# A change to a kernel

A Trainium2 kernel in raw Bass. Each change is traced through the code before it is run; then its result is given, and at the end why.

## The inputs

From the reference program:

~~~python
kernel_name = 'mk_gnn_preln_d1_gnn_r8_ce48a6'
_drawn_inputs = setup_inputs
def setup_inputs(seed: int=0):
    np.random.seed(seed)
    _w = jnp.asarray
    def _rec_inputs():
        import jax
        import jax.numpy as jnp
        _gk = jax.random.key(seed)
        x = -0.000202 + 1 * jax.random.normal(jax.random.fold_in(_gk, 1), (12500, 128), jnp.float32)
        src = jax.random.randint(jax.random.fold_in(_gk, 2), (400000,), 0, 12500, jnp.int32)
        dst = jax.random.randint(jax.random.fold_in(_gk, 3), (400000,), 0, 12500, jnp.int32)
        _o = jnp.argsort(dst, stable=True)
        src = src[_o]
        dst = dst[_o]
        edge_attr_32 = 0.000196303 + 1.00016 * jax.random.normal(jax.random.fold_in(_gk, 11), (400000, 32), jnp.float32)
        return (x, src, dst, edge_attr_32)
    x, src, dst, edge_attr_32 = _rec_inputs()
    def _L0_gnn_setup():
        import jax, jax.numpy as jnp
        import numpy as np
        N, E = (6250, 100000)
        ND, ED, OD = (128, 32, 128)
        key = jax.random.key(seed)
        ks = jax.random.split(key, 12)
        inp = {'x': jax.random.normal(ks[0], (N, ND), dtype=jnp.float32), 'ei': jax.random.randint(ks[1], (2, E), 0, N, dtype=jnp.int64), 'ea': jax.random.normal(ks[2], (E, ED), dtype=jnp.float32), 'w1': jax.random.normal(ks[3], (2 * ND + ED, OD), dtype=jnp.float32) / np.sqrt(2 * ND + ED), 'b1': jnp.zeros((OD,), dtype=jnp.float32), 'w2': jax.random.normal(ks[4], (OD, OD), dtype=jnp.float32) / np.sqrt(OD), 'b2': jnp.zeros((OD,), dtype=jnp.float32), 'w_ih': jax.random.normal(ks[5], (OD, 3 * ND), dtype=jnp.float32) / np.sqrt(OD), 'b_ih': jnp.zeros((3 * ND,), dtype=jnp.float32), 'w_hh': jax.random.normal(ks[6], (ND, 3 * ND), dtype=jnp.float32) / np.sqrt(ND), 'b_hh': jnp.zeros((3 * ND,), dtype=jnp.float32)}
        return inp
    _L0_gnn_all = _L0_gnn_setup()
    _L0_gnn_in = {k: v for k, v in _L0_gnn_all.items() if k in ('w1', 'b1', 'w2', 'b2', 'w_ih', 'b_ih', 'w_hh', 'b_hh')}
    del _L0_gnn_all
    return {'x': x, 'src': src, 'dst': dst, 'edge_attr_32': edge_attr_32, 'L0_gnn_w1': _L0_gnn_in['w1'], 'L0_gnn_b1': _L0_gnn_in['b1'], 'L0_gnn_w2': _L0_gnn_in['w2'], 'L0_gnn_b2': _L0_gnn_in['b2'], 'L0_gnn_w_ih': _L0_gnn_in['w_ih'], 'L0_gnn_b_ih': _L0_gnn_in['b_ih'], 'L0_gnn_w_hh': _L0_gnn_in['w_hh'], 'L0_gnn_b_hh': _L0_gnn_in['b_hh']}
def setup_inputs(seed=0):
    import zlib
    import numpy as np
    out = dict(_drawn_inputs(seed))
    spreads = {'L0_gnn_b1': (0.0, 0.1),
     'L0_gnn_b2': (0.0, 0.1),
     'L0_gnn_b_ih': (0.0, 0.766),
     'L0_gnn_b_hh': (0.0, 0.8)}
    factors = {}
    for name, (base, spread) in spreads.items():
        noise = np.random.default_rng([zlib.crc32(name.encode()), seed]).standard_normal(out[name].shape)
        drawn = base * np.exp(spread * noise) if base else spread * noise
        out[name] = jnp.asarray(drawn.astype(out[name].dtype))
    for name, factor in factors.items():
        out[name] = (out[name] * factor).astype(out[name].dtype)
    return out
~~~

## The kernel

This version passes the check below. Parts that the changes do not touch are left out, as marked.

~~~python
from contextlib import ExitStack
import concourse.bass as bass
from concourse import mybir
ALU = mybir.AluOpType
ACT = mybir.ActivationFunctionType
AX = mybir.AxisListType
F32 = mybir.dt.float32
I32 = mybir.dt.int32
P = 128
EPS = 1e-05
N = 12500
NT = -(-N // P)
NPAD = NT * P
NB = 7
LOADS_AHEAD = 4
DST_PARTS = LOADS_AHEAD + 1
N_ZERO_DVE = N // 3
POOL_FROM = 2
ACT_FROM = 6
BATCHES = NT // NB
TAIL = N - (NT - 1) * P
assert BATCHES % 2 == 0 and BATCHES * NB == NT
E = 400000
T = 5
G = 5
GE = T * P
GROUPS = E // GE
CHUNKS = GROUPS // G
TILES = GROUPS * T
assert CHUNKS * G * GE == E
ED = 32
WB = P - ED
W = WB - 1
BMAX = N - W
IOTA_PARTS = 5
assert W % IOTA_PARTS == 0
FN = N // CHUNKS
assert FN * CHUNKS == N
# ... lines 39 to 41 left out
NSETS = len(SETS)
SET_OF = {s: k for k, members in enumerate(SETS) for s in members}
STARTS = {members[0]: k for k, members in enumerate(SETS)}
ENDS = {members[-1]: k for k, members in enumerate(SETS)}
# ... lines 46 to 55 stand in the diff
    base_i_dram = nc.dram_tensor("base_i_dram", [CHUNKS, NSETS], I32, kind="Internal").ap()
    q_rows = nc.dram_tensor("q_rows", [NPAD, D], F32, kind="Internal").ap()
    sum_rows = nc.dram_tensor("sum_rows", [NPAD, ROW], F32, kind="Internal").ap()
    with ExitStack() as ctx:
        def sb(name, shape, dt=F32):
            return ctx.enter_context(nc.sbuf_tensor(name, shape, dt))
        def sem(name):
            return ctx.enter_context(nc.semaphore(name))
        def sems(name, n):
            return [sem(f"{name}{i}") for i in range(n)]
        acc = sb("acc", [P, NPAD])
        xt = acc[:, :].rearrange("p (n f) -> p n f", f=D)
        hT = sb("hT", [P, NPAD])
        low = sb("low", [P, NPAD])
        deg = low[0:1, :]
        SW = NB * D
        stage = [low[:, k * SW:(k + 1) * SW].rearrange("p (n f) -> p n f", f=D) for k in range(2)]
        at = 2 * SW
        dst_nat = low[0:CHUNKS, at:at + G * GE].bitcast(I32)
        at += G * GE
        w1_src = low[:, at:at + D]
        at += D
        w2_sb = low[:, at:at + D]
        at += D
        w2T = low[:, at:at + D]
        at += D
        wih_sb = low[:, at:at + GATES]
        at += GATES
        xn = [low[:, at + k * NB * D:at + (k + 1) * NB * D] for k in range(2)]
        at += 2 * NB * D
        hT_batch = [low[:, at + k * NB * D:at + (k + 1) * NB * D] for k in range(2)]
        at += 2 * NB * D
# ... lines 88 to 93 stand in the diff
        onehot = sb("onehot", [P, G, T, WB])
        base_bc = onehot[:, :, :, :].rearrange("p g t w -> p (g t w)")[:, 0:CHUNKS * NSETS]
        lhs = sb("lhs", [P, 1 + max(LHS_PLACE), T, PGAP])
        dst_row = sb("dst_row", [WB, 1 + max(DST_PLACE), GE], I32)
        node_at = sb("node_at", [P, CHUNKS * NSETS])
        iota_p = sb("iota_p", [P, 1])
# ... lines 100 to 105 stand in the diff
        iota_w = sb("iota_w", [P, IOTA_PARTS, W // IOTA_PARTS + 1])
        w2ih = sb("w2ih", [P, GATES])
        whh_sb = sb("whh_sb", [P, GATES])
        b2_col = sb("b2_col", [P, 1])
# ... lines 110 to 124 left out
        base_n = sb("base_n", [P, NSETS], I32)
# ... lines 126 to 128 left out
        flag_i = sb("flag_i", [1, 1], I32)
# ... lines 130 to 134 left out
        last_rz = rows[:, 0, :, :].rearrange("p t f -> p (t f)")[:, 0:2 * LN].rearrange("p (g n) -> p g n", g=2)
        last_cand = rows[:, 0, :, :].rearrange("p t f -> p (t f)")[:, 2 * LN:3 * LN]
        last_upd = rows[:, 1, 0:2, :].rearrange("p t f -> p (t f)")[:, 0:LN]
        last_x = rows[0:FN, 1, 2:2 + LAG, :]
        last_out = rows[0:FN, 2, 0:LAG, :]
        g_src, g_dst, g_out_idx = (idx[:, 0, k:k + 1] for k in range(3))
        g_p, g_q = rows[:, 0, 0, :], rows[:, 0, 1, :]
        g_sum, g_new = (rows[:, k, 0:2, :].rearrange("p t f -> p (t f)")[:, 0:ROW] for k in (1, 2))
        g_bc, g_eq, g_dup = (rows[:, 3, k, :] for k in range(3))
        g_earlier = rows[:, 4, 0, :]
        g_zero = rows[:, 4, 1:3, :].rearrange("p t f -> p (t f)")[:, 0:ROW]
        g_b1, g_one = rhs[0:1, 0, :], lhs[0:1, 0, 0, 0:P]
        g_cols = sb("g_cols", [P, 4])
        g_dstf, g_count, g_isdup, g_outf = (g_cols[:, k:k + 1] for k in range(4))
        ps = ctx.enter_context(nc.psum_tensor("ps", [P, 4096], F32))
        pre_ps = [ps[:, 1024 + k * 1024:1024 + k * 1024 + GE] for k in range(2)]
        seg_ps = ps[:, 3072:3072 + 2 * W]
        g_dst_ps = ps[:, 0:P]
        gate_ps = ps[:, 3584:3584 + 4 * FN].rearrange("p (g n) -> p g n", g=4)
# ... lines 154 to 159 stand in the diff
        p_ps = [ps[:, 2048 + k * 1024:2048 + k * 1024 + NB * D] for k in range(2)]
        setup_ps = ps[:, 0:512]
        violT_ps = ps[0:1, 4096 - P:4096 - P + CHUNKS]
        w1_in, weights_in, bias_in, dst_in, dstn_in = (sem(n) for n in ("w1_in", "weights_in", "bias_in", "dst_in", "dstn_in"))
        ident_zeroed, consts_ready, ranges_ready, viol_ready, violT_ready, flag_ready = (sem(n) for n in (
            "ident_zeroed", "consts_ready", "ranges_ready", "viol_ready", "violT_ready", "flag_ready"))
        base_stored, base_bc_in, base_i_in, eps_set, dve_chain = (sem(n) for n in ("base_stored", "base_bc_in", "base_i_in", "eps_set", "dve_chain"))
        w2T_ready, w2T_copied, w2ih_ready, w2ih_copied = (sem(n) for n in ("w2T_ready", "w2T_copied", "w2ih_ready", "w2ih_copied"))
        pad_zeroed, x_tail_in = sem("pad_zeroed"), sem("x_tail_in")
# ... lines 169 to 171 left out
        scaled, xn_dve_ready, xn_pool_ready, xn_act_ready, xT_ready, hT_ready, hT_kept = (sems(n, 2) for n in (
            "scaled", "xn_dve_ready", "xn_pool_ready", "xn_act_ready", "xT_ready", "hT_ready", "hT_kept"))
        p_ready, p_copied, p_stored = (sems(n, 2) for n in ("p_ready", "p_copied", "p_stored"))
        dst_rel_ready, ones_set, acc_zeroed, deg_zeroed = (sem(n) for n in ("dst_rel_ready", "ones_set", "acc_zeroed", "deg_zeroed"))
        idx_in, ea_in, dst_row_in, rows_in = (sems(n, G) for n in ("idx_in", "ea_in", "dst_row_in", "rows_in"))
        onehot_ready, lhs_ready, pre_ready = (sems(n, G) for n in ("onehot_ready", "lhs_ready", "pre_ready"))
        summed, message_ready, seg_ready = (sems(n, G) for n in ("summed", "message_ready", "seg_ready"))
        h_win_ready, q_ready, rhs_ready, acc_added = (sems(n, NSETS) for n in ("h_win_ready", "q_ready", "rhs_ready", "acc_added"))
# ... lines 180 to 185 stand in the diff
        g_gathered = sems("g_gathered", 3)
        g_bc_ready, g_bcT_ready, g_pre_ready, g_summed, g_message_ready, g_seg_ready, g_new_ready = (sem(n) for n in (
            "g_bc_ready", "g_bcT_ready", "g_pre_ready", "g_summed", "g_message_ready", "g_seg_ready", "g_new_ready"))
        g_sums_in, g_sumsT_ready, g_sumsT_kept = (sem(n) for n in ("g_sums_in", "g_sumsT_ready", "g_sumsT_kept"))
        block = ctx.enter_context(nc.Block())
        def wait(eng, s, value):
            if not (isinstance(value, int) and value <= 0):
                eng.wait_ge(s, value)
        def before(c, s, back):
            c2, s2 = (c, s - back) if s >= back else (c - 1, s - back + G)
            return None if isinstance(c, int) and c2 < 0 else (c2, s2)
        def holder(c, s, place):
            return before(c, s, next(b for b in range(1, G + 1) if place[(s - b) % G] == place[s]))
        def set_before(c, k):
            c2, k2 = (c, k - 1) if k else (c - 1, NSETS - 1)
            return None if isinstance(c, int) and c2 < 0 else (c2, k2)
        def over_chunks(eng, body, first=0):
            for c in range(first, LAG + 2):
# ... lines 204 to 206 left out
        def finishing(c):
            known = isinstance(c, int)
# ... lines 209 to 213 left out
        def choose(eng, fast, general):
            eng.wait_ge(flag_ready, 1)
            misfit = eng.value_load(flag_i[0:1, 0:1], min_val=0, max_val=1)
# ... lines 217 to 221 left out
        def _(sp):
            def load_x(k, par):
                xv = x[0:(NT - 1) * P, :].rearrange("(n p) f -> p n f", p=P)
                sp.dma_start(xt[:, bass.ds(k * NB, NB), :], xv[:, bass.ds(k * NB, NB), :]).then_inc(x_in[par], 16)
            pv = p_rows.rearrange("(n p) f -> p n f", p=P)
            def store(i, par):
                sp.wait_ge(p_copied[par], i + 1)
                sp.dma_start(pv[:, bass.ds((i * 2 + par) * NB, NB), :], stage[par]).then_inc(p_stored[par], 16)
# ... lines 230 to 234 left out
            sp.dma_start(w1_src, w1[0:D, :]).then_inc(w1_in, 16)
# ... lines 236 to 239 left out
            sp.dma_start(xt[0:TAIL, NT - 1, :], x[(NT - 1) * P:N, :]).then_inc(x_tail_in, 16)
            sp.dma_start(rhs[WB:P, :, :], w1[2 * D:2 * D + ED, :].unsqueeze(1).to_broadcast([ED, NSETS, D])).then_inc(weights_in, 16)
            sp.dma_start(rhs[W:WB, :, :], b1.unsqueeze(0).unsqueeze(0).to_broadcast([1, NSETS, D])).then_inc(weights_in, 16)
            sp.dma_start(w1_dst[:], w1[D:2 * D, :]).then_inc(weights_in, 16)
            sp.dma_start(w2_sb, w2).then_inc(weights_in, 16)
# ... lines 245 to 250 stand in the diff
                    load_next(i + LOADS_AHEAD, par)
                    store(i, par)
            i = turns - 1
            load_next(i + LOADS_AHEAD, 0)
            store(i, 0)
            k = BATCHES - 1
            sp.wait_ge(x_in[1], k // 2 * 16)
            xv = x[0:(NT - 1) * P, :].rearrange("(n p) f -> p n f", p=P)
# ... lines 259 to 265 stand in the diff
            part = GROUPS * T // DST_PARTS
            assert part * DST_PARTS == GROUPS * T
            def load_dst(k):
                sp.dma_start(dst_int[:, bass.ds(k * part, part)], dst_cols[:, bass.ds(k * part, part)]).then_inc(dst_in, 16)
            load_dst(0)
            with sp.Fori(turns, BATCHES // 2) as i:
# ... lines 272 to 274 left out
            def load_group(c, s):
                if not (isinstance(c, int) and c == 0):
                    load_indices(c, s)
                user = holder(c, s, LHS_PLACE)
                if user:
                    wait(sp, pre_ready[user[1]], user[0] + 1)
                sp.dma_start(lhs[WB:P, LHS_PLACE[s], :, 0:P],
                             ea_t[:, bass.ds(c * (G * GE) + s * GE, GE)].rearrange("f (t p) -> f t p", t=T)).then_inc(ea_in[s], 16)
                user = holder(c, s, DST_PLACE)
                if user:
                    wait(sp, lhs_ready[user[1]], user[0] + 1)
                sp.dma_start(dst_row[:, DST_PLACE[s], :],
                             dst_rows[bass.ds(c, 1), s * GE:(s + 1) * GE].to_broadcast([WB, GE])).then_inc(dst_row_in[s], 16)
            def chunk(c):
                for s in range(G):
                    load_group(c, s)
                if isinstance(c, int) and c == 0:
                    sp.wait_ge(acc_zeroed, 2)
                    for par in range(2):
# ... lines 294 to 302 stand in the diff
                    sp.dma_start(q_rows[bass.ds(j * P, P), :], g_q).then_inc(g_q_stored, 16)
                with sp.Fori(0, TILES) as t:
                    sp.wait_ge(g_scattered, t * 16 + 16)
                    sp.dma_start(g_src, src_tiles[bass.ds(t, 1), :].rearrange("o p -> p o")).then_inc(g_src_in, 16)
                    sp.dma_start(g_dst, dst_tiles[bass.ds(t, 1), :].rearrange("o p -> p o")).then_inc(g_dst_in, 16)
                    sp.dma_start(lhs[WB:P, 0, 0, 0:P], ea_t[:, bass.ds(t * P, P)]).then_inc(g_ea_in, 16)
                sp.wait_ge(g_scattered, TILES * 16 + 16)
                def load_sums(j):
                    wait(sp, g_sumsT_ready, j)
                    sp.dma_start(g_sum, sum_rows[bass.ds(j * P, P), :]).then_inc(g_sums_in, 16)
# ... lines 313 to 317 left out
        def _(pool):
# ... lines 319 to 327 left out
            def normalise(i, par, first):
                pool.wait_ge(shift_ready[par], i + 1)
                if not first:
                    pool.wait_ge(xT_ready[par], i)
                k = ACT_FROM - POOL_FROM
                xr = acc[:, bass.ds((i * 2 + par) * (NB * D) + POOL_FROM * D, k * D)].rearrange("p (n f) -> p n f", f=D)
# ... lines 334 to 337 left out
                nc.gpsimd.tensor_tensor(y, y, offset, ALU.add).then_inc(xn_pool_ready[par], 1)
            for par in range(2):
                normalise(0, par, True)
            with pool.Fori(1, BATCHES // 2) as i:
                for par in range(2):
                    normalise(i, par, False)
            for par in range(2):
                pool.wait_ge(p_stored[par], BATCHES // 2 * 16)
            arrived_reg = pool.alloc_register("indices_arrived")
            def chunk(c):
                arrived = c * 16 + 16
                if not isinstance(c, int):
                    pool.reg_add(arrived_reg, c * 16, 16)
                    arrived = arrived_reg
                for s in range(G):
# ... lines 353 to 366 stand in the diff
                pool.wait_ge(g_zeroed, 3)
                nc.gpsimd.affine_select(out=g_earlier, in_=g_earlier, compare_op=ALU.is_gt, fill=0.0, base=0,
                                        pattern=[[-1, P]], channel_multiplier=1).then_inc(g_mask_set, 1)
                pool.wait_ge(g_q_stored, NT * 16)
# ... lines 371 to 373 left out
                with pool.Fori(0, TILES) as t:
                    pool.reg_add(arrived, t * 16, 16)
                    pool.wait_ge(p_stored[1], BATCHES // 2 * 16)
# ... lines 377 to 379 left out
                    for gathered, (buffer, table, index) in zip(g_gathered, ((g_p, p_rows, g_src), (g_q, q_rows, g_dst), (g_sum, sum_rows, g_dst))):
                        pool.indirect_dma_start(out=buffer, out_offset=None, in_=table[:, :],
                                                in_offset=bass.IndirectOffsetOnAxis(ap=index, axis=0)).then_inc(gathered, 16)
# ... lines 383 to 385 left out
                    pool.indirect_dma_start(out=sum_rows[:, :], out_offset=bass.IndirectOffsetOnAxis(ap=g_out_idx, axis=0),
# ... lines 387 to 390 left out
        def _(act):
# ... lines 392 to 399 left out
            def normalise(i, par, first):
                act.wait_ge(shift_ready[par], i + 1)
                if not first:
                    act.wait_ge(xT_ready[par], i)
                for t in range(ACT_FROM, NB):
                    last = nc.scalar.activation(xn[par][:, t * D:(t + 1) * D],
                                                acc[:, bass.ds((i * 2 + par) * (NB * D) + t * D, D)], ACT.Identity,
                                                bias=shift[:, par, t:t + 1], scale=rstd[:, par, t:t + 1])
                last.then_inc(xn_act_ready[par], 1)
            def relu_tiles(i, par, first):
                act.wait_ge(xT_ready[par], i + 1)
                if not first:
                    act.wait_ge(p_ready[par], i)
                nc.scalar.activation(hT_batch[par], xT_ps[par], ACT.Relu).then_inc(hT_ready[par], 1)
                nc.scalar.activation(hT[:, bass.ds((i * 2 + par) * (NB * D), NB * D)], xT_ps[par], ACT.Relu).then_inc(hT_kept[par], 1)
            def copy_products(i, par, first):
                act.wait_ge(p_ready[par], i + 1)
                if not first:
                    act.wait_ge(p_stored[par], i * 16)
                nc.scalar.copy(stage[par].rearrange("p n f -> p (n f)"), p_ps[par]).then_inc(p_copied[par], 1)
            def turn(i, first):
                deviation(i, 1)
                normalise(i, 0, False)
                relu_tiles(i - 1, 1, first)
                copy_products(i - 1, 0, first)
# ... lines 425 to 427 left out
                copy_products(i - 1, 1, first)
# ... lines 429 to 435 left out
            with act.Fori(2, BATCHES // 2 - 1) as i:
                turn(i, False)
            i = BATCHES // 2 - 1
# ... lines 439 to 449 left out
            nc.scalar.copy(w2T, setup_ps[:, 0:D]).then_inc(w2T_copied, 1)
            act.wait_ge(w2ih_ready, 1)
            nc.scalar.copy(w2ih[:], setup_ps[:, 0:GATES]).then_inc(w2ih_copied, 1)
            act.wait_ge(w2ih_ready, 2)
            nc.scalar.copy(b2ih[:], setup_ps[0:1, 0:GATES]).then_inc(w2ih_copied, 1)
# ... lines 455 to 461 left out
            nc.scalar.copy(acc[:, N_ZERO_DVE:N], zero_col[:].to_broadcast([P, N - N_ZERO_DVE])).then_inc(acc_zeroed, 1)
            act.wait_ge(base_i_in, 16)
            for par in range(2):
                act.wait_ge(hT_kept[par], BATCHES // 2)
            def copy_window(c, k):
                b = nc.values_load(base_i[0:1, bass.ds(c * NSETS + k, 1)], (mybir.EngineType.Activation,), min_val=0, max_val=BMAX,
                                   skip_runtime_bounds_check_because=BASE_IN_RANGE)
                old = set_before(c, k)
                if old:
                    act.wait_ge(q_ready[old[1]], old[0] + 1)
                nc.scalar.copy(h_win[:], hT[:, bass.ds(b, W)]).then_inc(h_win_ready[k], 1)
            def copy_q(c, k):
# ... lines 474 to 482 stand in the diff
                act.dma_start(x_fin[:], x[bass.ds(n * FN, FN), :]).then_inc(x_fin_in, 16)
            def gate_activations(n):
                act.wait_ge(gates_ready, n + 1)
                wait(act, upd_ready, n)
                for g in range(2):
                    last = nc.scalar.activation(rz[:, g, :], gate_ps[:, g, :], ACT.Sigmoid, bias=brz_col[:, g:g + 1])
                last.then_inc(rz_ready, 1)
# ... lines 490 to 492 left out
            def store(n):
                act.wait_ge(out_ready, n + 1)
                act.dma_start(out[bass.ds(n * FN, FN), :], out_fin[:]).then_inc(stored, 16)
            def chunk(c):
                n, ending = finishing(c)
                for s in range(G):
                    if s == 0:
# ... lines 500 to 510 stand in the diff
                        load_x_fin(n)
                    if s == 3 and n is not None:
                        gate_activations(n)
                    if s == 4 and n is not None:
# ... lines 515 to 520 left out
            def finish_last():
                n = CHUNKS - LAG
                act.wait_ge(seg_ready[1], CHUNKS)
                act.dma_start(last_x, x[N - LN:N, :].rearrange("(k p) f -> p k f", p=FN)).then_inc(x_fin_in, 16)
                for g in range(2):
                    act.wait_ge(gates_ready, n + 1 + g)
                    nc.scalar.activation(last_rz[:, g, :], last_ps[g], ACT.Sigmoid, bias=brz_col[:, g:g + 1]).then_inc(rz_ready, 1)
                act.wait_ge(n_pre_ready, n + 1)
                nc.scalar.activation(last_cand, last_cand, ACT.Tanh, bias=bih_col[:, 2:3]).then_inc(cand_ready, 1)
                act.wait_ge(out_ready, n + 1)
                act.dma_start(out[N - LN:N, :].rearrange("(k p) f -> p k f", p=FN), last_out).then_inc(stored, 16)
# ... lines 532 to 544 stand in the diff
                    wait(act, g_q_stored, j * 16)
                    act.wait_ge(g_q_ready, j + 1)
                    nc.scalar.copy(g_q, seg_ps[:, 0:D]).then_inc(g_q_copied, 1)
                q_tile(0)
                with act.Fori(1, NT) as j:
                    q_tile(j)
                with act.Fori(0, TILES) as t:
                    act.wait_ge(g_summed, t + 1)
                    nc.scalar.activation(g_p, g_p, ACT.Relu).then_inc(g_message_ready, 1)
                with act.Fori(0, NT) as j:
                    act.wait_ge(g_sumsT_ready, j + 1)
                    nc.scalar.copy(acc[:, bass.ds(j * P, P)], seg_ps[:, 0:P])
                    nc.scalar.copy(deg[0:1, bass.ds(j * P, P)], gate_ps1[0:1, 0:P]).then_inc(g_sumsT_kept, 1)
# ... lines 558 to 561 left out
        def _(dve):
# ... lines 563 to 569 left out
            def statistics(i, par, first):
                turn = 1
                if not first:
# ... lines 573 to 575 left out
                for t in range(NB):
                    last = nc.vector.bn_stats(stats[:, par, t, :], acc[:, bass.ds((i * 2 + par) * (NB * D) + t * D, D)])
                last.then_inc(stats_done[par], 1)
                dve.wait_ge(eps_set, 1)
                dve.wait_ge(stats_done[par], turn)
                for t in range(NB):
                    last = nc.vector.bn_aggr(mv[:, par, t, :], stats[:, par, t, :])
                last.then_inc(aggr_done[par], 1)
            def scales(i, par, first):
                if not first:
# ... lines 586 to 591 left out
            def normalise(i, par, first):
                if not first:
                    dve.wait_ge(xT_ready[par], i)
                for t in range(POOL_FROM):
                    last = nc.vector.tensor_scalar(xn[par][:, t * D:(t + 1) * D],
                                                   acc[:, bass.ds((i * 2 + par) * (NB * D) + t * D, D)],
                                                   mv[:, par, t, 0:1], rstd[:, par, t:t + 1], ALU.subtract, ALU.mult)
                last.then_inc(xn_dve_ready[par], 1)
# ... lines 600 to 607 left out
            with dve.Fori(1, BATCHES // 2 - 1) as i:
# ... lines 609 to 614 left out
            i = BATCHES // 2 - 1
# ... lines 616 to 621 left out
            for k, members in enumerate(SETS):
                dn = dst_nat[:, members[0] * GE:(members[-1] + 1) * GE]
                nc.vector.tensor_reduce(gmin[0:CHUNKS, k:k + 1], dn, AX.X, ALU.min)
                last = nc.vector.tensor_reduce(gmax[0:CHUNKS, k:k + 1], dn, AX.X, ALU.max)
            link(last)
# ... lines 627 to 635 left out
            for par in range(2):
                dve.wait_ge(xT_ready[par], BATCHES // 2)
            nc.vector.memset(acc[:, 0:N_ZERO_DVE], 0.0).then_inc(acc_zeroed, 1)
            dve.wait_ge(bias_in, 48)
            nc.vector.tensor_tensor(brz_col[:], bih_col[:, 0:2], bhh_col[:, 0:2], ALU.add)
# ... lines 641 to 645 left out
            for k, members in enumerate(SETS):
                tiles = slice(members[0] * T, (members[-1] + 1) * T)
                nc.vector.tensor_tensor(dr[:, :, tiles], di[:, :, tiles], bc[:, :, k:k + 1].to_broadcast([P, CHUNKS, len(members) * T]),
                                        ALU.subtract).then_inc(dst_rel_ready, 1)
            nc.vector.tensor_scalar(node_at[:], base_bc, iota_p[:], None, ALU.add).then_inc(dst_rel_ready, 1)
            nc.vector.memset(lhs[2 * ED:WB, :, :, 0:P], 1.0).then_inc(ones_set, 1)
            dve.wait_ge(dst_rel_ready, 1 + NSETS)
            dve.wait_ge(ones_set, 1)
            def build_onehot(c, s):
                wait(dve, seg_ready[s], c)
                for t in range(T):
                    last = nc.vector.tensor_scalar(onehot[:, s, t, 0:W].rearrange("p (b a) -> p b a", b=W // IOTA_PARTS),
                                                   iota_w[:, :, 0:W // IOTA_PARTS],
                                                   dst_rel[:, bass.ds(c * (G * T) + s * T + t, 1)], None, ALU.is_equal)
                last.then_inc(onehot_ready[s], 1)
            def build_lhs(c, s):
                dve.wait_ge(dst_row_in[s], c * 16 + 16)
                wait(dve, seg_ready[SETS[SET_OF[s]][-1]], c)
                user = holder(c, s, LHS_PLACE)
                if user:
                    wait(dve, pre_ready[user[1]], user[0] + 1)
# ... lines 667 to 677 stand in the diff
                dve.wait_ge(seg_ready[SETS[k][-1]], c + 1)
                old = set_before(c, k)
                if old:
                    dve.wait_ge(acc_added[old[1]], old[0] * 2 + 2)
                sg = seg_ps
                nc.vector.tensor_tensor(acc[:, bass.ds(b, W)], acc[:, bass.ds(b, W)], sg[:, 0:W], ALU.add).then_inc(acc_added[k], 1)
                nc.vector.tensor_tensor(deg[0:1, bass.ds(b, W)], deg[0:1, bass.ds(b, W)], sg[0:1, W:2 * W],
                                        ALU.add).then_inc(acc_added[k], 1)
            def candidate_pre(n):
                dve.wait_ge(rz_ready, n + 1)
                nc.vector.scalar_tensor_tensor(out=upd[:], in0=gate_ps[:, 3, :], scalar=bhh_col[:, 2:3], in1=rz[:, 0, :],
                                               op0=ALU.add, op1=ALU.mult).then_inc(fin_chain, 1)
                dve.wait_ge(fin_chain, n * 3 + 1)
                nc.vector.tensor_tensor(cand[:], upd[:], gate_ps[:, 2, :], ALU.add).then_inc(n_pre_ready, 1)
            def update(n):
                dve.wait_ge(cand_ready, n + 1)
                h = hT[:, bass.ds(n * FN, FN)]
# ... lines 695 to 698 left out
                nc.vector.tensor_tensor(upd[:], upd[:], cand[:], ALU.add).then_inc(upd_ready, 1)
            def residual(n):
                dve.wait_ge(back_ready, n + 1)
                dve.wait_ge(x_fin_in, n * 16 + 16)
                wait(dve, stored, n * 16)
                nc.vector.tensor_tensor(out_fin[:], x_fin[:], back_ps, ALU.add).then_inc(out_ready, 1)
            def chunk(c):
                n, ending = finishing(c)
                for s in range(G):
                    build_onehot(c, s)
                    build_lhs(c, s)
# ... lines 710 to 720 stand in the diff
                        candidate_pre(n)
                    if s == 4 and n is not None:
                        update(n)
            def fin(n):
# ... lines 725 to 727 left out
            def finish_last():
                n = CHUNKS - LAG
                dve.wait_ge(rz_ready, n + 1)
                nc.vector.scalar_tensor_tensor(out=last_upd, in0=last_ps[3], scalar=bhh_col[:, 2:3], in1=last_rz[:, 0, :],
                                               op0=ALU.add, op1=ALU.mult).then_inc(fin_chain, 1)
                dve.wait_ge(fin_chain, n * 3 + 1)
                nc.vector.tensor_tensor(last_cand, last_upd, last_ps[2], ALU.add).then_inc(n_pre_ready, 1)
                dve.wait_ge(cand_ready, n + 1)
                nc.vector.tensor_tensor(last_upd, hT[:, N - LN:N], last_cand, ALU.subtract).then_inc(fin_chain, 1)
# ... lines 737 to 740 left out
                nc.vector.tensor_tensor(last_upd, last_upd, last_cand, ALU.add).then_inc(upd_ready, 1)
                dve.wait_ge(x_fin_in, n * 16 + 16)
                dve.wait_ge(back_ready, n + 1)
                nc.vector.tensor_tensor(last_out, last_x, last_back, ALU.add).then_inc(out_ready, 1)
            def fast():
# ... lines 746 to 748 left out
                add_pre(c, G - 2)
                add_segments(c, 0)
                add_pre(c, G - 1)
                add_segments(c, 1)
                finish_last()
            def general():
# ... lines 755 to 757 left out
                with dve.Fori(0, TILES) as t:
# ... lines 759 to 769 left out
                    then(nc.vector.tensor_reduce(g_count, g_eq, AX.X, ALU.add))
                    then(nc.vector.tensor_tensor(g_dup, g_eq, g_earlier, ALU.mult))
                    then(nc.vector.tensor_reduce(g_isdup, g_dup, AX.X, ALU.max))
                    then(nc.vector.scalar_tensor_tensor(out=g_outf, in0=g_isdup, scalar=float(2 * NPAD), in1=g_dstf,
                                                        op0=ALU.mult, op1=ALU.add))
# ... lines 775 to 778 left out
                    then(nc.vector.tensor_tensor(g_p, g_p, pre_ps[0][:, 0:D], ALU.add))
                    assert step[0] == steps
                    nc.vector.tensor_tensor(g_p, g_p, g_q, ALU.add).then_inc(g_summed, 1)
                    nc.vector.tensor_tensor(g_new[:, D:D + 1], g_sum[:, D:D + 1], g_count, ALU.add)
                    dve.wait_ge(g_seg_ready, t + 1)
                    nc.vector.tensor_tensor(g_new[:, 0:D], g_sum[:, 0:D], seg_ps[:, 0:D], ALU.add).then_inc(g_new_ready, 1)
# ... lines 785 to 790 left out
        def _(pe):
            pe.wait_ge(consts_ready, 1)
            pe.wait_ge(w1_in, 16)
            def transpose_rows(i, par, first):
# ... lines 795 to 797 left out
                if not first:
                    pe.wait_ge(hT_kept[par], i)
                for t in range(NB):
                    last = nc.tensor.transpose(xT_ps[par][:, t * D:(t + 1) * D], xn[par][:, t * D:(t + 1) * D], ident[:])
                last.then_inc(xT_ready[par], 1)
            def products(i, par, first):
                pe.wait_ge(hT_ready[par], i + 1)
                if not first:
                    pe.wait_ge(p_copied[par], i)
                for t in range(NB):
                    last = nc.tensor.matmul(p_ps[par][:, t * D:(t + 1) * D], hT_batch[par][:, t * D:(t + 1) * D], w1_src,
                                            start=True, stop=True)
                last.then_inc(p_ready[par], 1)
# ... lines 811 to 815 left out
            with pe.Fori(1, BATCHES // 2 - 1) as i:
# ... lines 817 to 820 left out
            i = BATCHES // 2 - 1
            transpose_rows(i, 1, False)
            products(i, 0, False)
            products(i, 1, False)
# ... lines 825 to 831 stand in the diff
            pe.wait_ge(w2ih_copied, 1)
            pe.wait_ge(bias_in, 48)
            nc.tensor.matmul(setup_ps[0:1, 0:GATES], b2_col[:], wih_sb, start=True, stop=True).then_inc(w2ih_ready, 1)
            pe.wait_ge(w2ih_copied, 2)
            pe.wait_ge(viol_ready, 1)
            nc.tensor.transpose(violT_ps, viol[0:CHUNKS, 2:3], ident[0:CHUNKS, 0:CHUNKS]).then_inc(violT_ready, 1)
            def window_product(c, k):
                old = set_before(c, k)
                if old:
                    pe.wait_ge(rhs_ready[old[1]], old[0] + 1)
                pe.wait_ge(h_win_ready[k], c + 1)
                nc.tensor.matmul(q_ps, h_win[:], w1_dst[:], start=True, stop=True).then_inc(q_ready[k], 1)
            def pre_activation(c, s):
                old = before(c, s, {0: 1, 1: 3}.get(s, 2))
                if old:
                    pe.wait_ge(summed[old[1]], old[0] + 1)
                k = SET_OF[s]
# ... lines 849 to 862 stand in the diff
                first, last = s in STARTS, s in ENDS
                sg = seg_ps
                for t in range(T):
                    done = nc.tensor.matmul(sg[:, 0:W], rows[:, s, t, :], onehot[:, s, t, 0:W], start=(first and t == 0), stop=(last and t == T - 1))
                if last:
                    for j in SETS[k]:
                        done = nc.tensor.matmul(sg[0:1, W:2 * W], count[0:W, j:j + 1], ident[0:W, 0:W], start=(j in STARTS), stop=(j == s))
                done.then_inc(seg_ready[s], 1)
            def gates(n):
                if not (isinstance(n, int) and n == 0):
                    wait(pe, out_ready, n)
                a, d, h = (v[:, bass.ds(n * FN, FN)] for v in (acc, deg, hT))
                for g in range(3):
                    cols = slice(g * D, (g + 1) * D)
                    nc.tensor.matmul(gate_ps[:, g, :], w2ih[:, cols], a, start=True, stop=False)
                    last = nc.tensor.matmul(gate_ps[:, g, :], b2ih[0:1, cols], d, start=False, stop=(g == 2))
# ... lines 879 to 881 left out
            def back(n):
                pe.wait_ge(upd_ready, n + 1)
                nc.tensor.transpose(back_ps, upd[:], ident[:]).then_inc(back_ready, 1)
            def chunk(c):
                n, ending = finishing(c)
                for s in range(G):
                    if s in STARTS:
                        window_product(c, STARTS[s])
                    old = before(c, s, 1)
                    if old:
                        pre_activation(*old)
                    old = before(c, s, 2)
                    if old:
                        segment_sums(*old)
                    if s == 0 and ending is not None:
                        back(ending)
# ... lines 898 to 900 left out
            def fin(n):
                gates(n)
                back(n)
            def fast():
                over_chunks(pe, chunk)
                back(CHUNKS - LAG - 1)
                c = CHUNKS - 1
                pre_activation(c, G - 1)
# ... lines 909 to 914 stand in the diff
                nc.tensor.matmul(last_ps[3], whh_sb[:, 2 * D:3 * D], h, start=True, stop=True)
                segment_sums(c, G - 1)
                pe.wait_ge(acc_added[NSETS - 1], CHUNKS * 2)
                a, d = acc[:, N - LN:N], deg[0:1, N - LN:N]
                for g in (2, 0, 1):
                    cols = slice(g * D, (g + 1) * D)
                    nc.tensor.matmul(last_ps[g], w2ih[:, cols], a, start=(g == 2), stop=False)
                    last = nc.tensor.matmul(last_ps[g], b2ih[0:1, cols], d, start=False, stop=True)
                    if g < 2:
                        last.then_inc(gates_ready, 1)
# ... lines 925 to 927 left out
                for k in range(LAG):
                    last = nc.tensor.transpose(last_back[:, k, :], last_upd[:, k * FN:(k + 1) * FN], ident[:])
                last.then_inc(back_ready, 1)
            def general():
                pe.wait_ge(g_zeroed, 3)
                pe.wait_ge(g_b1_in, 16)
                def q_tile(j):
                    pe.wait_ge(g_h_ready, j + 1)
                    wait(pe, g_q_copied, j)
# ... lines 937 to 941 left out
                with pe.Fori(0, TILES) as t:
# ... lines 943 to 945 left out
                    nc.tensor.matmul(pre_ps[0][:, 0:D], lhs[WB:P, 0, 0, 0:P], rhs[WB:P, 0, :], start=True,
# ... lines 947 to 949 left out
                def transpose_sums(j):
                    pe.wait_ge(g_sums_in, j * 16 + 16)
                    wait(pe, g_sumsT_kept, j)
# ... lines 953 to 960 left out
_OUTS = [((N, D), "float32")]
def kernel(**inputs):
# ... lines 963 to 966 left out
    src = _np.asarray(inputs["src"])
    dst = _np.asarray(inputs["dst"])
    w = {k: _np.ascontiguousarray(inputs["L0_gnn_" + k]) for k in ("w1", "b1", "w2", "b2", "w_ih", "b_ih", "w_hh", "b_hh")}
    for k in ("b_ih", "b_hh"):
        w[k] = _np.ascontiguousarray(w[k].reshape(3, D).T)
    laid = {
        "x": _np.ascontiguousarray(inputs["x"]),
        "src_cols": _np.ascontiguousarray(src.reshape(GROUPS, T, P).transpose(0, 2, 1).reshape(GROUPS * P, T)),
        "dst_cols": _np.ascontiguousarray(dst.reshape(GROUPS * T, P).T),
        "dst_rows": _np.ascontiguousarray(dst.reshape(CHUNKS, G * GE)),
        "src_tiles": _np.ascontiguousarray(src.reshape(TILES, P)),
        "dst_tiles": _np.ascontiguousarray(dst.reshape(TILES, P)),
        "ea_t": _np.ascontiguousarray(_np.asarray(inputs["edge_attr_32"]).T),
# ... lines 980 to 986 left out
    for i, (shape, dtype) in enumerate(_OUTS):
# ... lines 988 to 992 left out
~~~

## The check

Each version is built for the chip and then run in the instruction-level simulator with its race detector on. The run must end, and the outputs must be finite and agree with the reference within bounds. A version can fail by a data race, a semaphore race, a deadlock, NaN or inf, wrong values, a read of memory that it has not written, or a refusal by the build. The simulator fills memory that was never written with NaN and refuses most reads of bytes that still belong to an earlier tile. The race detector takes semaphore waits and drains, with what follows from them, as order. Queue order serves between TensorE's matmuls and transposes, except in the row-tile case below; on another engine it does not order a compute instruction's write after an earlier compute instruction's read, whatever the distance. It also counts as data races, when nothing orders them, two engines on one PSUM bank and 32-partition quadrant, reads included; two matmuls from different row tiles of one tiling mode into one bank and quadrant; and two Pool instructions in which different Q7 cores both read or both write the same 16 partitions, the cores being counted from each operand's start partition. A wait on an engine's compute instruction covers its earlier compute instructions. Most reads of SBUF or PSUM bytes last written under another tensor's name are refused, padding included.

## Change 1, to the kernel above

~~~diff
--- before.py
+++ after.py
@@ -46,10 +46,19 @@
 LHS_PLACE = (0, 1, 2, 0, 1)
 DST_PLACE = (0, 1, 0, 1, 0)
 PGAP = P + 4
+PICKED_TILE = G * T - 1
+LAST = G - 1
+PICKS_DVE = (0, 16, 8, 8, 0)
+PICKS_ACT = (16, 24, 16, 16, 24)
+N_DVE, N_ACT = sum(PICKS_DVE), sum(PICKS_ACT)
+assert N_DVE + N_ACT == P
+IN_RANGE = "src holds node indices, 0 to N - 1"
 BASE_IN_RANGE = "the window's base is a least node index, and a minimum holds it at BMAX"
 D = 128
 GATES = 3 * D
 ROW = D + 4
+def gather_tiles(s):
+    return T - 1 if s == LAST else T
 def gnn_kernel(nc, x, src_cols, dst_cols, dst_rows, src_tiles, dst_tiles, ea_t, w1, b1, w2, b2, w_ih, b_ih, w_hh, b_hh, out):
     p_rows = nc.dram_tensor("p_rows", [NPAD, D], F32, kind="Internal").ap()
     base_f_dram = nc.dram_tensor("base_f_dram", [CHUNKS, NSETS], F32, kind="Internal").ap()
@@ -88,6 +97,8 @@
         base_i = low[ED:ED + 1, at:at + CHUNKS * NSETS].bitcast(I32)
         at += CHUNKS * NSETS
         assert at <= NPAD
+        pick_dve = low[2 * ED:2 * ED + 1, 0:CHUNKS * N_DVE].bitcast(I32)
+        pick_act = low[3 * ED:3 * ED + 1, 0:CHUNKS * N_ACT].bitcast(I32)
         dst_int = sb("dst_int", [P, GROUPS * T], I32)
         dst_rel = dst_int[:, :].bitcast(F32)
         rows = sb("rows", [P, G, T, D])
@@ -100,6 +111,8 @@
         rhs = sb("rhs", [P, NSETS, D])
         h_win = sb("h_win", [P, W])
         w1_dst = sb("w1_dst", [P, D])
+        w1_keep = sb("w1_keep", [P, D])
+        picked = sb("picked", [P, P])
         idx = sb("idx", [P, G, T], I32)
         count = sb("count", [WB, G])
         ident = sb("ident", [P, P])
@@ -154,6 +167,7 @@
         back_ps = ps[0:FN, 3584:3584 + D]
         gate_ps1 = ps[0:1, 3584:3584 + P]
         q_ps = ps[0:W, 0:D]
+        direct_ps = ps[:, 512:512 + D]
         last_ps = [ps[:, b * 512:b * 512 + LN] for b in (0, 1, 2, 4)]
         last_back = ps[0:FN, 3584:3584 + LAG * D].rearrange("p (k f) -> p k f", k=LAG)
         xT_ps = [ps[:, k * 1024:k * 1024 + NB * D] for k in range(2)]
@@ -180,6 +194,7 @@
         gates_ready, rz_ready, n_pre_ready, cand_ready, upd_ready, back_ready, out_ready, x_fin_in, stored = (sem(n) for n in (
             "gates_ready", "rz_ready", "n_pre_ready", "cand_ready", "upd_ready", "back_ready", "out_ready", "x_fin_in", "stored"))
         fin_chain = sem("fin_chain")
+        pick_in, picked_dve, picked_act, direct_ready = (sem(n) for n in ("pick_in", "picked_dve", "picked_act", "direct_ready"))
         g_zeroed, g_mask_set, g_scattered, g_chain, g_b1_in = (sem(n) for n in ("g_zeroed", "g_mask_set", "g_scattered", "g_chain", "g_b1_in"))
         g_h_ready, g_q_ready, g_q_copied, g_q_stored = (sem(n) for n in ("g_h_ready", "g_q_ready", "g_q_copied", "g_q_stored"))
         g_src_in, g_dst_in, g_ea_in = (sem(n) for n in ("g_src_in", "g_dst_in", "g_ea_in"))
@@ -245,6 +260,7 @@
             sp.dma_start(wih_sb, w_ih).then_inc(weights_in, 16)
             sp.dma_start(whh_sb[:], w_hh).then_inc(weights_in, 16)
             sp.dma_start(dst_nat, dst_rows).then_inc(dstn_in, 16)
+            sp.dma_start(w1_keep[:], w1[0:D, :]).then_inc(weights_in, 16)
             turns = BATCHES // 2 - LOADS_AHEAD
             with sp.Fori(0, turns - 1) as i:
                 for par in range(2):
@@ -259,7 +275,7 @@
             sp.dma_start(xt[:, k * NB:NT - 1, :], xv[:, k * NB:NT - 1, :]).then_inc(x_in[1], 16)
             store(i, 1)
             def load_indices(c, s):
-                wait(sp, rows_in[s], c * (16 * T))
+                wait(sp, rows_in[s], c * (16 * gather_tiles(s)))
                 sp.dma_start(idx[:, s, :], src_cols[bass.ds(c * (G * P) + s * P, P), :]).then_inc(idx_in[s], 16)
             for s in range(G):
                 load_indices(0, s)
@@ -294,9 +310,14 @@
                         sp.wait_ge(p_stored[par], BATCHES // 2 * 16)
                         sp.wait_ge(hT_kept[par], BATCHES // 2)
                     sp.dma_start(deg[0:1, 0:N], acc[0:1, 0:N]).then_inc(deg_zeroed, 16)
+                    sp.wait_ge(ranges_ready, 1)
+                    sp.wait_ge(w2ih_copied, 2)
+                    nodes = src_tiles.rearrange("(c k) p -> k c p", k=G * T)[PICKED_TILE:PICKED_TILE + 1, :, :]
+                    for row, first, last in ((pick_dve, 0, N_DVE), (pick_act, N_DVE, P)):
+                        sp.dma_start(row.rearrange("o (c e) -> o c e", e=last - first), nodes[:, :, first:last]).then_inc(pick_in, 16)
             def general():
                 for s in range(G):
-                    sp.wait_ge(rows_in[s], 16 * T)
+                    sp.wait_ge(rows_in[s], 16 * gather_tiles(s))
                 sp.dma_start(g_b1, b1.unsqueeze(0)).then_inc(g_b1_in, 16)
                 with sp.Fori(0, NT) as j:
                     sp.wait_ge(g_q_copied, j + 1)
@@ -353,14 +374,14 @@
                     pool.wait_ge(p_stored[1], BATCHES // 2 * 16)
                     pool.wait_ge(idx_in[s], arrived)
                     wait(pool, seg_ready[s], c)
-                    for t in range(T):
+                    for t in range(gather_tiles(s)):
                         pool.indirect_dma_start(
                             out=rows[:, s, t, :], out_offset=None, in_=p_rows[:, :],
                             in_offset=bass.IndirectOffsetOnAxis(ap=idx[:, s, t:t + 1], axis=0)).then_inc(rows_in[s], 16)
             chunk(0)
             def general():
                 for s in range(G):
-                    pool.wait_ge(rows_in[s], 16 * T)
+                    pool.wait_ge(rows_in[s], 16 * gather_tiles(s))
                 nc.gpsimd.memset(g_zero, 0.0).then_inc(g_zeroed, 1)
                 nc.gpsimd.memset(g_one, 1.0).then_inc(g_zeroed, 1)
                 nc.gpsimd.memset(g_earlier, 1.0).then_inc(g_zeroed, 1)
@@ -474,9 +495,25 @@
                 act.wait_ge(q_ready[k], c + 1)
                 wait(act, pre_ready[SETS[k][-1]], c)
                 nc.scalar.copy(rhs[0:W, k, :], q_ps).then_inc(rhs_ready[k], 1)
+            def load_picks(c, s):
+                if isinstance(c, int) and c == 0:
+                    act.wait_ge(pick_in, 32)
+                _, nodes = nc.values_load_multi_w_load_instructions(
+                    pick_act[0:1, bass.ds(c * N_ACT + sum(PICKS_ACT[:s]), PICKS_ACT[s])], (mybir.EngineType.Activation,),
+                    min_val=0, max_val=N - 1, skip_runtime_bounds_check_because=IN_RANGE)
+                return nodes
+            def pick_columns(c, s, nodes):
+                wait(act, pre_ready[LAST], c)
+                for e, node in enumerate(nodes, N_DVE + sum(PICKS_ACT[:s])):
+                    last = nc.scalar.copy(picked[:, e:e + 1], hT[:, bass.ds(node, 1)])
+                last.then_inc(picked_act, 1)
+            def relu_direct(c):
+                act.wait_ge(pre_ready[LAST], c + 1)
+                wait(act, seg_ready[LAST], c)
+                nc.scalar.activation(rows[:, LAST, T - 1, :], direct_ps, ACT.Relu).then_inc(direct_ready, 1)
             def relu_message(c, s):
                 act.wait_ge(summed[s], c + 1)
-                m = rows[:, s, :, :]
+                m = rows[:, s, 0:gather_tiles(s), :]
                 nc.scalar.activation(m, m, ACT.Relu).then_inc(message_ready[s], 1)
             def load_x_fin(n):
                 wait(act, out_ready, n)
@@ -500,11 +537,15 @@
                         copy_window(c, 0)
                     old = before(c, s, 2)
                     if old:
+                        if old[1] == LAST:
+                            relu_direct(old[0])
                         relu_message(*old)
                     if s in STARTS:
                         copy_q(c, STARTS[s])
                     if s + 1 in STARTS:
                         copy_window(c, STARTS[s + 1])
+                    if PICKS_ACT[s]:
+                        pick_columns(c, s, load_picks(c, s))
                     if s == 1 and ending is not None:
                         store(ending)
                     if s == 2 and n is not None:
@@ -532,13 +573,14 @@
                 act.wait_ge(stored, (n + 1) * 16)
             def fast():
                 over_chunks(act, chunk)
-                for back in (2, 1):
-                    relu_message(CHUNKS - 1, G - back)
+                relu_message(CHUNKS - 1, LAST - 1)
+                relu_direct(CHUNKS - 1)
+                relu_message(CHUNKS - 1, LAST)
                 store(CHUNKS - LAG - 1)
                 finish_last()
             def general():
                 for s in range(G):
-                    act.wait_ge(rows_in[s], 16 * T)
+                    act.wait_ge(rows_in[s], 16 * gather_tiles(s))
                 def q_tile(j):
                     wait(act, g_q_ready, j)
                     nc.scalar.copy(g_bc, hT[:, bass.ds(j * P, P)]).then_inc(g_h_ready, 1)
@@ -667,11 +709,24 @@
                 nc.vector.tensor_scalar(lhs[0:W, LHS_PLACE[s], :, 0:P], dst_row[0:W, DST_PLACE[s], :].rearrange("w (t p) -> w t p", t=T),
                                         node_at[0:W, bass.ds(c * NSETS + SET_OF[s], 1)], 0.0, ALU.is_equal, ALU.add,
                                         accum_out=count[0:W, s:s + 1]).then_inc(lhs_ready[s], 1)
+            def load_picks(c, s):
+                if isinstance(c, int) and c == 0:
+                    dve.wait_ge(pick_in, 32)
+                _, nodes = nc.values_load_multi_w_load_instructions(
+                    pick_dve[0:1, bass.ds(c * N_DVE + sum(PICKS_DVE[:s]), PICKS_DVE[s])], (mybir.EngineType.DVE,),
+                    min_val=0, max_val=N - 1, skip_runtime_bounds_check_because=IN_RANGE)
+                return nodes
+            def pick_columns(c, s, nodes):
+                wait(dve, pre_ready[LAST], c)
+                for e, node in enumerate(nodes, sum(PICKS_DVE[:s])):
+                    last = nc.vector.tensor_copy(picked[:, e:e + 1], hT[:, bass.ds(node, 1)])
+                last.then_inc(picked_dve, 1)
             def add_pre(c, s):
+                k = gather_tiles(s)
                 dve.wait_ge(pre_ready[s], c + 1)
-                dve.wait_ge(rows_in[s], c * (16 * T) + 16 * T)
-                r = rows[:, s, :, :].rearrange("p t f -> p (t f)")
-                nc.vector.tensor_tensor(r, r, pre_ps[s % 2], ALU.add).then_inc(summed[s], 1)
+                dve.wait_ge(rows_in[s], c * (16 * k) + 16 * k)
+                r = rows[:, s, 0:k, :].rearrange("p t f -> p (t f)")
+                nc.vector.tensor_tensor(r, r, pre_ps[s % 2][:, 0:k * D], ALU.add).then_inc(summed[s], 1)
             def add_segments(c, k):
                 b = nc.values_load(base_i[0:1, bass.ds(c * NSETS + k, 1)], (mybir.EngineType.DVE,), min_val=0, max_val=BMAX,
                                    skip_runtime_bounds_check_because=BASE_IN_RANGE)
@@ -710,11 +765,14 @@
                     old = before(c, s, 2)
                     if old:
                         add_pre(*old)
+                    nodes = load_picks(c, s) if PICKS_DVE[s] else ()
                     old = before(c, s, 3)
                     if old and old[1] in ENDS:
                         if isinstance(c, int) and c == 1:
                             dve.wait_ge(deg_zeroed, 16)
                         add_segments(old[0], ENDS[old[1]])
+                    if nodes:
+                        pick_columns(c, s, nodes)
                     if s == 0 and ending is not None:
                         residual(ending)
                     if s == 3 and n is not None:
@@ -825,7 +883,7 @@
             for par in range(2):
                 pe.wait_ge(hT_kept[par], BATCHES // 2)
                 pe.wait_ge(p_copied[par], BATCHES // 2)
-            pe.wait_ge(weights_in, 16 * 6)
+            pe.wait_ge(weights_in, 16 * 7)
             nc.tensor.transpose(setup_ps[:, 0:D], w2_sb, ident[:]).then_inc(w2T_ready, 1)
             pe.wait_ge(w2T_copied, 1)
             nc.tensor.matmul(setup_ps[:, 0:GATES], w2T, wih_sb, start=True, stop=True).then_inc(w2ih_ready, 1)
@@ -849,14 +907,22 @@
                 pe.wait_ge(rhs_ready[k], c + 1)
                 pe.wait_ge(lhs_ready[s], c + 1)
                 pe.wait_ge(ea_in[s], c * 16 + 16)
-                for t in range(T):
+                for t in range(gather_tiles(s)):
                     last = nc.tensor.matmul(pre_ps[s % 2][:, t * D:(t + 1) * D], lhs[:, LHS_PLACE[s], t, 0:P],
                                             rhs[:, k, :], start=True, stop=True)
+                if s == LAST:
+                    wait(pe, direct_ready, c)
+                    nc.tensor.matmul(direct_ps, lhs[:, LHS_PLACE[s], T - 1, 0:P], rhs[:, k, :], start=True, stop=False)
+                    pe.wait_ge(picked_dve, (c + 1) * sum(n > 0 for n in PICKS_DVE))
+                    pe.wait_ge(picked_act, (c + 1) * sum(n > 0 for n in PICKS_ACT))
+                    last = nc.tensor.matmul(direct_ps, picked[:], w1_keep[:], start=False, stop=True)
                 last.then_inc(pre_ready[s], 1)
             def segment_sums(c, s):
                 k = SET_OF[s]
                 pe.wait_ge(onehot_ready[s], c + 1)
                 pe.wait_ge(message_ready[s], c + 1)
+                if s == LAST:
+                    pe.wait_ge(direct_ready, c + 1)
                 old = set_before(c, k)
                 if s in STARTS and old:
                     pe.wait_ge(acc_added[old[1]], old[0] * 2 + 2)
@@ -909,6 +975,7 @@
                 segment_sums(c, G - 2)
                 pe.wait_ge(rhs_ready[NSETS - 1], CHUNKS)
                 pe.wait_ge(summed[G - 2], CHUNKS)
+                pe.wait_ge(direct_ready, CHUNKS)
                 h = hT[:, N - LN:N]
                 for g in range(2):
                     nc.tensor.matmul(last_ps[g], whh_sb[:, g * D:(g + 1) * D], h, start=True, stop=False)
~~~

### Trace

1. The diff, hunk by hunk.
   - Constants: `PICKED_TILE` = 24, `LAST` = 4, `PICKS_DVE`, `PICKS_ACT`, `gather_tiles` (4 for s=4, else 5).
   - Views `pick_dve` (`low` row 64, 4000 columns) and `pick_act` (`low` row 96, 12000 columns).
   - Tensors `w1_keep` and `picked`, 512 bytes per partition each; `direct_ps`, PSUM columns 512 to 639.
   - Semaphores `pick_in`, `picked_dve`, `picked_act`, `direct_ready`.
   - SP: a seventh `weights_in` load, smaller `rows_in` counts, and two pick loads at the end of chunk 0.
   - Pool: four gathers for s=4; general path counts.
   - ACT: `load_picks`, `pick_columns`, `relu_direct`, shorter `relu_message`, new tail order.
   - DVE: `load_picks`, `pick_columns`, shorter `add_pre`, new calls in `chunk`.
   - PE: `weights_in` 112, direct matmuls, `direct_ready` waits in `segment_sums` and the tail.

2. Do the picks cover the tile? `PICKS_DVE` sums to 32 and `PICKS_ACT` to 96, 128 in all. SP reads `nodes` at k=24 of `(c k)`: row c*25+24 of `src_tiles`, which is group 4, tile 4 of chunk c. DVE takes edges 0 to 31, ACT 32 to 127. ACT's columns start at `N_DVE + sum(PICKS_ACT[:s])`, matching its slice of `nodes`. For c=124, ACT ends at 124*96+96 = 12000, inside `NPAD` = 12544. Indexing holds.

3. Is the arithmetic equal to the gather? `picked[:, e]` is `hT[:, node]`, so `picked.T @ w1_keep` gives h[node] @ w1[0:D], the row that `p_rows` holds. The first matmul has `start=True`, the second `start=False`, with the same columns and full partitions. The values agree.

4. Do the pick loads destroy live data in `low`? Rows 64 and 96 hold pieces of `stage`, `dst_nat`, `w1_src`, `w2_sb`, `w2T`, `wih_sb`, `xn` and `hT_batch`. SP first waits for `p_stored` and `hT_kept` of both parities, for `acc_zeroed` 2, `ranges_ready` 1 and `w2ih_copied` 2. The DVE `acc_zeroed` memset follows the `dst_nat` reductions, and `w2ih_copied` 2 follows the last matmul on `wih_sb`. `base_i` is in row 32 and `deg` in row 0. No conflict on the printed lines.

5. PSUM. `direct_ps` is in bank 1; `q_ps` is bank 0, `pre_ps` banks 2 to 5, `seg_ps` 6, gates 7. PE waits for `direct_ready` c before it starts bank 1 again, and ACT reads after `pre_ready[LAST]` c+1. `last_ps[1]` is bank 1, guarded by `pe.wait_ge(direct_ready, CHUNKS)`. The setup use by `xT_ps` is closed by `hT_kept`. Clean.

6. SBUF space. `acc`, `hT`, `low`: 3*50176 = 150528. `dst_int` 12500, `rows` 12800, `onehot` 9600, `lhs` 7920, `dst_row` 5120 bring 198468. The other allocations include left-out lines (110 to 124), so no total can be formed. The growth is 1024 bytes.

7. Which sets? `fast` on DVE does `add_pre(c, 3)`, `add_segments(c, 0)`, `add_pre(c, 4)`, `add_segments(c, 1)` after the loop. With `before(c, s, 3)` for segments, set 0 ends at s=2, so the starts are 0 and 3. The next steps need only that 0 and 1 share a set.

8. When do the pick loads get issued? In SP's `chunk(0)` the loop `for s in range(G): load_group(c, s)` runs whole first; the two loads to `pick_in` come after it. So every wait in the five `load_group` calls must be met before `pick_in` moves.
   - s=0, 1: no holder in chunk 0.
   - s=2: `DST_PLACE` 0, last held by s=0: `lhs_ready[0]` >= 1.
   - s=3: `LHS_PLACE` 0, held by s=0: `pre_ready[0]` >= 1; `DST_PLACE` 1, held by s=1: `lhs_ready[1]` >= 1.
   - s=4: `LHS_PLACE` 1, held by s=1: `pre_ready[1]` >= 1; `DST_PLACE` 0: b=1 gives place[3] = 1, b=2 gives place[2] = 0, so `holder` returns (0, 2) and SP waits for `lhs_ready[2]` >= 1.

9. Can ACT hold these up? At c=0, s=0 it does `copy_window(0, 0)`, `copy_q(0, 0)` and then `load_picks(0, 0)`, which stops on `act.wait_ge(pick_in, 32)`. `rhs_ready[0]` is already 1. PE then does `pre_activation(0, 0)` at s=1 and `(0, 1)` at s=2, needing only `lhs_ready[0]`, `lhs_ready[1]`, `ea_in` and `rhs_ready[0]`. So `pre_ready[0]` and `pre_ready[1]` can reach 1, and ACT's wait alone does not close a cycle.

10. Can DVE hold them up? Its `chunk(0)` by hand:
    - s=0: `build_onehot(0, 0)`, `build_lhs(0, 0)`; `lhs_ready[0]` = 1; `PICKS_DVE[0]` = 0, no pick load.
    - s=1: `build_onehot(0, 1)`, `build_lhs(0, 1)`; `lhs_ready[1]` = 1; `before(0, 1, 2)` is None; `PICKS_DVE[1]` = 16, so `load_picks(0, 1)` issues `dve.wait_ge(pick_in, 32)`.
    - s=2 would issue `build_lhs(0, 2)`, the printed increment of `lhs_ready[2]`.

    DVE therefore stands in front of `build_lhs(0, 2)` until `pick_in` is 32. SP stands in `load_group(0, 4)` until `lhs_ready[2]` is 1, and both pick loads lie behind that. Neither can move.

11. Does anything break this cycle? `pick_in` is incremented only by the two SP loads. `load_picks` tests `c == 0` as an int, true in the unrolled first trip of `over_chunks` (`for c in range(first, LAG + 2)`). The left-out lines 746 to 748 leave the printed chunk order alone. The race detector has no say in a wait that never ends. In a middle trip (c=60) there would be no `pick_in` wait, so only the first chunk matters, and it is never left.

12. Other places, briefly. `rows_in[4]` gets 64 per chunk, and SP, DVE and the general path all use 16*4. `weights_in` has seven loads counted as 112. `picked_dve` rises 3 per chunk (16, 8, 8) and `picked_act` 5. `picked` is rewritten only after `pre_ready[LAST]` c. The last tile of `rows` for s=4 is written by `relu_direct` after `seg_ready[LAST]` c and read after `direct_ready` c+1. All consistent.

13. Weighing. The data flow, banks and counts look sound. The cycle of SP at `lhs_ready[2]` and DVE at `pick_in` follows from program order on two queues, on every schedule, in chunk 0. The run should stop there before any output.

Verdict before the run: it deadlocks (chance of passing: 4 in 100).

### Result

The version deadlocked.

~~~text
DeadlockException: Deadlock detected!
simulate(): machine quiescent with 25 timeline(s) still parked — deadlock:
  Core 0: SP waits for DVE, DVE waits for SP.
  The program has branches, so an instruction said to be still to come may never run.
  Core 0: SP is stuck at I-220 (DMACopy, kernel.py:302): lhs_ready2 (Sem185) is 0 and must be >= 1. DVE I-5468 (TensorScalarPtr, kernel.py:709) would add 1, but comes 38 instructions after I-5365, where DVE is stuck; 4 more instructions would add to it.
  Core 0: DVE is stuck at I-5365 (TensorLoad, kernel.py:715): pick_in (Sem226) is 0 and must be >= 32. SP I-229 (DMACopy, kernel.py:317) would add 16, but comes 5 instructions after I-220, where SP is stuck; 1 more instruction would add to it.
  Core 0: PE is stuck at I-7527 (Matmult, kernel.py:932): message_ready0 (Sem198) is 0 and must be >= 1. ACT I-1501 (Activation, kernel.py:517) would add 1, but comes 82 instructions after I-1233, where ACT is stuck; 4 more instructions would add to it.
  Core 0: ACT is stuck at I-1233 (TensorLoad, kernel.py:501
~~~

## Trying a fix

Step 10, with step 8, found it: SP in `load_group(0, 4)` waits for `lhs_ready2` >= 1 before the loads for `pick_in`, while DVE waits for `pick_in` >= 32 before `build_lhs(0, 2)`. The pick loads must precede SP's dependent group loads. PE follows; the ACT entry is cut off.

~~~diff
--- before.py
+++ after.py
@@ -305,15 +305,16 @@
                 for s in range(G):
                     load_group(c, s)
+                    if s == 1 and isinstance(c, int) and c == 0:
+                        sp.wait_ge(acc_zeroed, 2)
+                        for par in range(2):
+                            sp.wait_ge(p_stored[par], BATCHES // 2 * 16)
+                            sp.wait_ge(hT_kept[par], BATCHES // 2)
+                        sp.wait_ge(ranges_ready, 1)
+                        sp.wait_ge(w2ih_copied, 2)
+                        nodes = src_tiles.rearrange("(c k) p -> k c p", k=G * T)[PICKED_TILE:PICKED_TILE + 1, :, :]
+                        for row, first, last in ((pick_dve, 0, N_DVE), (pick_act, N_DVE, P)):
+                            sp.dma_start(row.rearrange("o (c e) -> o c e", e=last - first), nodes[:, :, first:last]).then_inc(pick_in, 16)
                 if isinstance(c, int) and c == 0:
-                    sp.wait_ge(acc_zeroed, 2)
-                    for par in range(2):
-                        sp.wait_ge(p_stored[par], BATCHES // 2 * 16)
-                        sp.wait_ge(hT_kept[par], BATCHES // 2)
                     sp.dma_start(deg[0:1, 0:N], acc[0:1, 0:N]).then_inc(deg_zeroed, 16)
-                    sp.wait_ge(ranges_ready, 1)
-                    sp.wait_ge(w2ih_copied, 2)
-                    nodes = src_tiles.rearrange("(c k) p -> k c p", k=G * T)[PICKED_TILE:PICKED_TILE + 1, :, :]
-                    for row, first, last in ((pick_dve, 0, N_DVE), (pick_act, N_DVE, P)):
-                        sp.dma_start(row.rearrange("o (c e) -> o c e", e=last - first), nodes[:, :, first:last]).then_inc(pick_in, 16)
             def general():
                 for s in range(G):
~~~

Groups 0 and 1 have no holder in chunk 0, so the picks need only setup waits that ACT, DVE and PE appear to meet before `chunk`. All waits guarding `low` move with them, while the `deg` copy keeps its later place. No space or count changes. The main risks are a left-out setup dependency and a race that the deadlock hid. Chance of passing: 83 in 100.

The patched version passed the check.

The run confirms that the cycle is gone and, in the simulator, that the moved waits still guard `low`; the patched version was not run on a chip. The patch cures the fault. It gives up some freedom: groups 2 to 4 now load behind the setup waits. The cause's "must precede SP's dependent group loads" is too wide: groups 2 and 3 need only `lhs_ready[0]` and `lhs_ready[1]`, which DVE raises before its pick wait, and `pre_ready[0]`, which PE raises without either engine's picks, so behind `load_group(0, 2)` or `load_group(0, 3)` would do.

## Why change 1 failed

The rule is the code's: each queue keeps its order, and a wait placed before the increment that frees its setter is never met. Before the change the late block carried only `deg_zeroed`, which DVE awaits at c == 1, after all its builds of chunk 0, so the late place was harmless. A chip would hang too (not run); the Trainium skill's page on debugging hangs lists unsatisfiable semaphore waits as a cause.

The trace in hindsight. The forecast before the first run was right. Step 10, with the holders of step 8, decided it, and step 9 rightly kept ACT out of the cycle. Recounted, the holders, the 32 and 96 picks, the 12000 columns and the 198468 bytes hold. Step 7 infers the set starts from the printed order of DVE's tail, since `SETS` itself is left out. Step 11 says of unseen lines that they "leave the printed chunk order alone"; that is a guess, and the message bears it out for this cycle. The pass of the patched version settles, for the path that ran in the simulator, the doubts of steps 3 to 5 and 12 on values, overwritten `low` rows, banks and counts. No second fault showed.

To carry over. When a change adds a wait early in an engine's chunk for a load on another queue, list every wait that stands before that load in its own queue, and check that none needs an increment issued after the new wait.
